# Moving the first routing stage (top-2 choice, rank matmuls, pair placement) into the third attention iteration, with PSUM waits and gpsimd work re-ordered

A Trainium2 kernel in raw Bass, reviewed for correctness before it was run.

## The reference

~~~python
import numpy as np
import jax
import jax.numpy as jnp
def _softmax(x, axis=-1):
    return jax.nn.softmax(x, axis=axis)
def _gelu(x):
    return jax.nn.gelu(x, approximate=True)
def _silu(x):
    return jax.nn.silu(x)
def _sigmoid(x):
    return jax.nn.sigmoid(x)
def _layernorm(x, axis=-1, eps=1e-05):
    m = jnp.mean(x, axis=axis, keepdims=True)
    v = jnp.var(x, axis=axis, keepdims=True)
    return (x - m) / jnp.sqrt(v + eps)
def _scatter_add(tgt, idx, src, axis=0):
    return tgt.at[idx].add(src)
def _segment_sum(src, seg, n):
    return jax.ops.segment_sum(src, seg, n)
kernel_name = 'mk_flamingo_gated_d1_seqx_r4_eba8a0'
def setup_inputs(seed: int=0):
    np.random.seed(seed)
    _w = jnp.asarray
    def _rec_inputs():
        import jax
        import jax.numpy as jnp
        _rk = jax.random.key(seed)
        x = -0.0005207 + 1.001 * jax.random.normal(jax.random.fold_in(_rk, 1), (2, 1024, 256), jnp.float32)
        _lenS = 1024 - jax.random.randint(jax.random.fold_in(_rk, 7), (2,), 0, max(1, 1024 // 4) + 1, jnp.int32)
        _lenS2 = 77 - jax.random.randint(jax.random.fold_in(_rk, 8), (2,), 0, max(1, 77 // 4) + 1, jnp.int32)
        _ctx_1024P = jax.random.normal(jax.random.fold_in(_rk, 11), (2, 16, 256), jnp.float32)
        _ctx_1024c = jax.random.dirichlet(jax.random.fold_in(_rk, 511), 0.3 * jnp.ones((16,), jnp.float32), (2, 77))
        _ctx_1024t = jnp.einsum('bsk,bkd->bsd', _ctx_1024c, _ctx_1024P)
        _ctx_1024t = _ctx_1024t * jax.lax.rsqrt(jnp.mean(jnp.square(_ctx_1024t)) + 1e-12) * 0.953939
        ctx_1024 = 4.13588e-05 + 0.999923 * (_ctx_1024t + 0.3 * jax.random.normal(jax.random.fold_in(_rk, 611), (2, 77, 256), jnp.float32))
        _g = jax.random.normal(jax.random.fold_in(_rk, 9001), (2, 1), jnp.float32)
        _g = jnp.sign(_g) * jnp.maximum(jnp.abs(_g), 1.0) + (_g == 0) * 1.0
        g_xattn = _g[0]
        g_ffn = _g[1]
        return (x, ctx_1024, g_xattn, g_ffn)
    x, ctx_1024, g_xattn, g_ffn = _rec_inputs()
    def _L0_xattn_setup():
        import jax, jax.numpy as jnp
        import numpy as np
        D_MODEL = 256
        N_HEADS = 16
        HEAD_DIM = D_MODEL // N_HEADS
        key = jax.random.key(seed)
        ks = jax.random.split(key, 10)
        B, Lq, Lkv = (4, 128, 512)
        s = 1.0 / np.sqrt(D_MODEL)
        return {'q': jax.random.normal(ks[0], (B, Lq, D_MODEL), jnp.float32), 'kv': jax.random.normal(ks[1], (B, Lkv, D_MODEL), jnp.float32), 'Wq': jax.random.normal(ks[2], (D_MODEL, D_MODEL), jnp.float32) * s, 'bq': jnp.zeros((D_MODEL,), jnp.float32), 'Wk': jax.random.normal(ks[3], (D_MODEL, D_MODEL), jnp.float32) * s, 'bk': jnp.zeros((D_MODEL,), jnp.float32), 'Wv': jax.random.normal(ks[4], (D_MODEL, D_MODEL), jnp.float32) * s, 'bv': jnp.zeros((D_MODEL,), jnp.float32), 'Wo': jax.random.normal(ks[5], (D_MODEL, D_MODEL), jnp.float32) * s, 'bo': jnp.zeros((D_MODEL,), jnp.float32)}
    _L0_xattn_all = _L0_xattn_setup()
    _L0_xattn_in = {k: v for k, v in _L0_xattn_all.items() if k in ('Wq', 'bq', 'Wk', 'bk', 'Wv', 'bv', 'Wo', 'bo')}
    del _L0_xattn_all
    def _L0_ffn_setup():
        import jax, jax.numpy as jnp
        import numpy as np
        D, H, E, K = (256, 256, 8, 2)
        def _moe(x, router_w, w_in, b_in, w_out, b_out):
            B, S, Dm = x.shape
            T = B * S
            x2 = x.reshape(T, Dm)
            logits = x2 @ router_w
            probs = jax.nn.softmax(logits, axis=-1)
            top_p, top_e = jax.lax.top_k(probs, K)
            flat_e = top_e.reshape(-1)
            flat_p = top_p.reshape(-1)
            tok = jnp.repeat(jnp.arange(T), K)
            order = jnp.argsort(flat_e)
            se, sp, st = (flat_e[order], flat_p[order], tok[order])
            xd = x2[st]
            N = xd.shape[0]
            h = jnp.zeros((N, H), x.dtype)
            for e in range(E):
                m = (se == e)[:, None]
                h = h + jnp.where(m, jax.nn.gelu(xd @ w_in[e] + b_in[e]), 0.0)
            y = jnp.zeros((N, Dm), x.dtype)
            for e in range(E):
                m = (se == e)[:, None]
                y = y + jnp.where(m, h @ w_out[e] + b_out[e], 0.0)
            y = y * sp[:, None]
            out = jnp.zeros((T, Dm), x.dtype).at[st].add(y)
            return out.reshape(B, S, Dm)
        key = jax.random.key(seed)
        ks = jax.random.split(key, 5)
        s = lambda k, shape, scale: jax.random.normal(k, shape, dtype=jnp.float32) * scale
        return {'input_batch': s(ks[0], (2, 128, D), 1.0), 'router_w': s(ks[1], (D, E), D ** (-0.5)), 'w_in': s(ks[2], (E, D, H), D ** (-0.5)), 'b_in': jnp.zeros((E, H), jnp.float32), 'w_out': s(ks[3], (E, H, D), H ** (-0.5)), 'b_out': jnp.zeros((E, D), jnp.float32)}
    _L0_ffn_all = _L0_ffn_setup()
    _L0_ffn_in = {k: v for k, v in _L0_ffn_all.items() if k in ('router_w', 'w_in', 'b_in', 'w_out', 'b_out')}
    del _L0_ffn_all
    return {'x': x, 'ctx_1024': ctx_1024, 'g_xattn': g_xattn, 'g_ffn': g_ffn, 'L0_xattn_Wq': _L0_xattn_in['Wq'], 'L0_xattn_bq': _L0_xattn_in['bq'], 'L0_xattn_Wk': _L0_xattn_in['Wk'], 'L0_xattn_bk': _L0_xattn_in['bk'], 'L0_xattn_Wv': _L0_xattn_in['Wv'], 'L0_xattn_bv': _L0_xattn_in['bv'], 'L0_xattn_Wo': _L0_xattn_in['Wo'], 'L0_xattn_bo': _L0_xattn_in['bo'], 'L0_ffn_router_w': _L0_ffn_in['router_w'], 'L0_ffn_w_in': _L0_ffn_in['w_in'], 'L0_ffn_b_in': _L0_ffn_in['b_in'], 'L0_ffn_w_out': _L0_ffn_in['w_out'], 'L0_ffn_b_out': _L0_ffn_in['b_out']}
def reference(x, ctx_1024, g_xattn, g_ffn, L0_xattn_Wq, L0_xattn_bq, L0_xattn_Wk, L0_xattn_bk, L0_xattn_Wv, L0_xattn_bv, L0_xattn_Wo, L0_xattn_bo, L0_ffn_router_w, L0_ffn_w_in, L0_ffn_b_in, L0_ffn_w_out, L0_ffn_b_out):
    import jax
    import jax.numpy as jnp
    def _L0_xattn_ref(q, kv, Wq, bq, Wk, bk, Wv, bv, Wo, bo):
        import jax, jax.numpy as jnp
        import numpy as np
        D_MODEL = 256
        N_HEADS = 16
        HEAD_DIM = D_MODEL // N_HEADS
        B, Lq, _ = q.shape
        Lkv = kv.shape[1]
        qh = (q @ Wq.T + bq).reshape(B, Lq, N_HEADS, HEAD_DIM)
        kh = (kv @ Wk.T + bk).reshape(B, Lkv, N_HEADS, HEAD_DIM)
        vh = (kv @ Wv.T + bv).reshape(B, Lkv, N_HEADS, HEAD_DIM)
        scale = 1.0 / np.sqrt(HEAD_DIM).astype(np.float32)
        scores = jnp.einsum('bqhd,bkhd->bhqk', qh, kh) * scale
        attn = jax.nn.softmax(scores, axis=-1)
        ctx = jnp.einsum('bhqk,bkhd->bqhd', attn, vh).reshape(B, Lq, D_MODEL)
        out = ctx @ Wo.T + bo
        return out
    def _L0_ffn_ref(input_batch, router_w, w_in, b_in, w_out, b_out):
        import jax, jax.numpy as jnp
        import numpy as np
        D, H, E, K = (256, 256, 8, 2)
        def _moe(x, router_w, w_in, b_in, w_out, b_out):
            B, S, Dm = x.shape
            T = B * S
            x2 = x.reshape(T, Dm)
            logits = x2 @ router_w
            probs = jax.nn.softmax(logits, axis=-1)
            top_p, top_e = jax.lax.top_k(probs, K)
            flat_e = top_e.reshape(-1)
            flat_p = top_p.reshape(-1)
            tok = jnp.repeat(jnp.arange(T), K)
            order = jnp.argsort(flat_e)
            se, sp, st = (flat_e[order], flat_p[order], tok[order])
            xd = x2[st]
            N = xd.shape[0]
            h = jnp.zeros((N, H), x.dtype)
            for e in range(E):
                m = (se == e)[:, None]
                h = h + jnp.where(m, jax.nn.gelu(xd @ w_in[e] + b_in[e]), 0.0)
            y = jnp.zeros((N, Dm), x.dtype)
            for e in range(E):
                m = (se == e)[:, None]
                y = y + jnp.where(m, h @ w_out[e] + b_out[e], 0.0)
            y = y * sp[:, None]
            out = jnp.zeros((T, Dm), x.dtype).at[st].add(y)
            return out.reshape(B, S, Dm)
        return _moe(input_batch, router_w, w_in, b_in, w_out, b_out)
    x = x + jnp.tanh(g_xattn[0]) * _L0_xattn_ref(_layernorm(x, axis=-1), ctx_1024, L0_xattn_Wq, L0_xattn_bq, L0_xattn_Wk, L0_xattn_bk, L0_xattn_Wv, L0_xattn_bv, L0_xattn_Wo, L0_xattn_bo)
    x = x + jnp.tanh(g_ffn[0]) * _L0_ffn_ref(_layernorm(x, axis=-1), L0_ffn_router_w, L0_ffn_w_in, L0_ffn_b_in, L0_ffn_w_out, L0_ffn_b_out)
    return x
_drawn_inputs = setup_inputs
def setup_inputs(seed=0):
    import zlib
    import numpy as np
    out = dict(_drawn_inputs(seed))
    spreads = {'L0_xattn_bq': (0.0, 0.268),
     'L0_xattn_bk': (0.0, 0.8),
     'L0_xattn_bv': (0.0, 0.1),
     'L0_xattn_bo': (0.0, 0.1),
     'L0_ffn_b_in': (0.0, 0.315),
     'L0_ffn_b_out': (0.0, 0.1)}
    factors = {}
    for name, (base, spread) in spreads.items():
        noise = np.random.default_rng([zlib.crc32(name.encode()), seed]).standard_normal(out[name].shape)
        drawn = base * np.exp(spread * noise) if base else spread * noise
        out[name] = jnp.asarray(drawn.astype(out[name].dtype))
    for name, factor in factors.items():
        out[name] = (out[name] * factor).astype(out[name].dtype)
    return out
~~~

## The kernel before

This version passed the check below.

Parts that the change does not touch are left out, as marked.

~~~python
from contextlib import ExitStack
import numpy as np
import concourse.bass as bass
from concourse import mybir
F32 = mybir.dt.float32
F32R = mybir.dt.float32r
F16 = mybir.dt.float16
I32 = mybir.dt.int32
U32 = mybir.dt.uint32
ALU = mybir.AluOpType
ACT = mybir.ActivationFunctionType
AX_X = mybir.AxisListType.X
P = 128
BATCH, SEQ, D = 2, 1024, 256
KV, NH, DH = 77, 16, 16
E, TOPK = 8, 2
TOK = BATCH * SEQ
TILES = TOK // P
BLK = 4
BLOCKS = TILES // BLK
BN = BLK * P
HH = NH // 2
LAST = 2 * BLOCKS - 1
HALF = HH * KV
CH = 5
XP = 3
REST = 2 * KV - P
PAD = 32 - REST
HT = TILES // BATCH
STAGES = [(0, 8), (8, 12), (12, 16)]
SIZE = [t1 - t0 for t0, t1 in STAGES]
GROUP = [0, 0, 1]
GT = [12, 4]
PAIRS = [GT[n] * P * TOPK for n in range(2)]
NT = [(PAIRS[n] - E) // P + E for n in range(2)]
JB = NT[0]
ALL = NT[0] + NT[1]
Q = TOPK * HT
SEGS = 3 * E
PACK = 8
WORDS = [-(-NT[n] // PACK) for n in range(2)]
LIST = WORDS[0] * PACK
XRING = 14
W = D + 1
XL = 8
HOLD = 15
REP = 12
YU = 5
YZ = 3
YC_AT = JB + 9
COMBINE_AT = JB + 7
YRING = 16
EPS = 1e-5
AFTER = {
# ... lines 55 to 96 left out
def build(nc, a, place):
    ctx = ExitStack()
    with ctx:
        early, late = ExitStack(), ExitStack()
        def sb(name, shape, dt, st=ctx):
            return st.enter_context(nc.sbuf_tensor(name, shape, dt))
        def sem(name):
            return ctx.enter_context(nc.semaphore(name))
# ... lines 105 to 215 left out
        def pair(name, n=2):
            return ctx.enter_context(nc.psum_tensor(name, [P, n, 512], F32))
# ... lines 218 to 224 left out
        slots = [nc.dram_tensor(f"slots{n}", [NT[n] * P, W], F32, kind="Internal").ap() for n in range(2)]
        y_rows = [nc.dram_tensor(f"y_rows{n}", [PAIRS[0] + NT[n] * P, D], F32, kind="Internal").ap()
# ... lines 227 to 249 left out
        z_ready, zT_ps, z_hi, z_lo = sem("z_ready"), sem("zT_ps"), sem("z_hi"), sem("z_lo")
        q_ps, q_hi, q_lo = sem("q_ps"), sem("q_hi"), sem("q_lo")
        sm_ps, sm_red, mT_ps, m_ready = sem("sm_ps"), sem("sm_red"), sem("mT_ps"), sem("m_ready")
        s_ps, exp_done, pv_ps, normed = sem("s_ps"), sem("exp_done"), sem("pv_ps"), sem("normed")
        den_ps, r_ready, c_hi, c_lo, o_ps = sem("den_ps"), sem("r_ready"), sem("c_hi"), sem("c_lo"), sem("o_ps")
        x1_ready, z2_ready, z2T_ps, z2T_ready = sem("x1_ready"), sem("z2_ready"), sem("z2T_ps"), sem("z2T_ready")
        lg_ps, lg_ready = sem("lg_ps"), sem("lg_ready")
        dif_ready, e_ready, m_done, rank_ps = sem("dif_ready"), sem("e_ready"), sem("m_done"), sem("rank_ps")
        rank_taken = sem("rank_taken")
        ex_ready = sem("ex_ready")
        xT_ps, x_hi, x_lo = sem("xT_ps"), sem("x_hi"), sem("x_lo")
# ... lines 261 to 284 left out
        def pz(b):
            return pG if b <= 1 else pM
        def m_slot(b, h):
            return (b + 1) % 2 if b else h
        def maxima(b, h):
            return b + 2 if b else h + 1
        def score_banks(n):
            return [pA[:, 0, :], pA[:, 1, :]] + ([pM[:, 0, :], pM[:, 1, :]] if n == LAST else
                                                 [pA[:, 2, :], pA[:, 3, :]])
        def den_bank(n):
            return pA[:, 1 if n == LAST else 3, :]
        def value_bank(n):
            return pM[:, 0, :] if n == LAST else pA[:, 2, :]
        def unit(blk, half):
            return (2 * blk + half) % 3
        block = ctx.enter_context(nc.Block())
        @block.sync
        def _(sp):
# ... lines 303 to 316 left out
            sp.dma_start(rw[:], a["router"].rearrange("(k p) e -> p k e", p=P)).then_inc(s_rw, 16)
            for b in range(2, BLOCKS):
                sp.dma_start(x_sb[:, b * BLK:(b + 1) * BLK, :], x_t[b]).then_inc(s_x[b], 16)
            for g in range(2):
# ... lines 321 to 327 left out
            for u in range(2 * E):
# ... lines 329 to 332 left out
                if u >= 2:
                    sp.wait_ge(stage_used, u - 1)
                w = a["w_out" if which else "w_in"]
                sp.dma_start(stage[:, u % 2, :].rearrange("p (k n) -> p k n", k=2),
                             w[e].rearrange("(k p) n -> p k n", p=P)).then_inc(s_stage[u % 2], 16)
# ... lines 338 to 341 left out
            def load_slots(j):
                n = int(j >= JB)
                l = j - n * JB
                if j == 0:
                    sp.wait_ge(s_ps, 2 * XP * BLOCKS)
                    rows_sent(0)
                if j == PACK:
# ... lines 349 to 384 left out
        def _(pool):
            step = [0]
            def link(ins):
                step[0] += 1
                ins.then_inc(pool_step, 1)
                pool.wait_ge(pool_step, step[0])
            def inv_std(which, n, src, done):
                pool.wait_ge(src, n + 1)
                if which or n >= 3:
# ... lines 394 to 417 left out
            def key_columns(b, part, dst, done):
# ... lines 419 to 422 left out
                for h in range(2):
                    nc.gpsimd.tensor_tensor(
                        dst[b][:, h, P:2 * P].rearrange("p (r c) -> p r c", c=32),
                        part[:, h, (b + 1) * KV - 32:(b + 1) * KV].unsqueeze(1).broadcast_to([P, 4, 32]),
                        c("mask_kr").rearrange("p (r c) -> p r c", c=32), ALU.mult).then_inc(done, 1)
            inv_std(0, 0, var1, rstd1)
            pool.wait_ge(wq_h, 1)
            nc.gpsimd.tensor_tensor(wq_lo[:].rearrange("p k n -> p (k n)"), stage[:, 0, :],
# ... lines 431 to 446 left out
            value_block(1)
            inv_std(0, 1, var1, rstd1)
            value_block(2)
            value_block(3)
# ... lines 451 to 453 left out
            for g in range(2):
# ... lines 455 to 461 left out
                if g == 0:
                    inv_std(0, 2, var1, rstd1)
            split_weights(0, 4)
            inv_std(0, 3, var1, rstd1)
            inv_std(1, 0, var2, rstd2)
            split_weights(4, 12)
            inv_std(1, 1, var2, rstd2)
            split_weights(12, 2 * E)
            def number_rows(s, k, h):
                t0, n = STAGES[s][0] % HT, SIZE[s] // 2
                pool.wait_ge(z2_ready, s + 2)
                if k:
                    pool.wait_ge(s_first[s][h], 16 * n)
                row = k * GT[GROUP[s]] + (0, 8, 0)[s] + h * n
                nc.gpsimd.tensor_copy(z2[int(s > 0)][:, t0 + h * n:t0 + (h + 1) * n, D:W],
                                      c("out_row")[:, row:row + n].unsqueeze(2)).then_inc(row_ready, 1)
            def send(s, k, t):
                q, h = k * SIZE[s] + t, 2 * t // SIZE[s]
                if q == 0:
                    pool.wait_ge(pos_ready, s + 1)
                    pool.wait_ge(s_fill[GROUP[s]], 16)
                if t % (SIZE[s] // 2) == 0:
                    pool.wait_ge(row_ready, 4 * s + 2 * k + h + 1)
                pool.indirect_dma_start(
                    out=slots[GROUP[s]], out_offset=bass.IndirectOffsetOnAxis(ap=pos_u[:, s, q:q + 1], axis=0),
                    in_=z2[int(s > 0)][:, STAGES[s][0] % HT + t, :], in_offset=None,
                ).then_inc(s_second[s] if k else s_first[s][h], 16)
            def scatter(j):
                pool.wait_ge(y_ready, j + 1)
                pool.wait_ge(dst_ready, j + 1)
                pool.indirect_dma_start(
                    out=y_rows[int(j >= JB)], out_offset=bass.IndirectOffsetOnAxis(ap=dst_i[:, j:j + 1], axis=0),
                    in_=y_sb[:, j % YRING, :], in_offset=None,
                ).then_inc(s_ys[j % YRING], 16)
            def send_stage(s):
                n = SIZE[s] // 2
                number_rows(s, 0, 0)
                number_rows(s, 0, 1)
                for t in range(SIZE[s]):
                    send(s, 0, t)
                    if s == 0 and t == 2:
                        inv_std(1, 2, var2, rstd2)
                for h in range(2):
                    number_rows(s, 1, h)
                    for t in range(h * n, (h + 1) * n):
                        send(s, 1, t)
                        if s == 0 and t == 1:
                            inv_std(1, 3, var2, rstd2)
            send_stage(0)
            send_stage(1)
            for j in range(HOLD):
                scatter(j)
            number_rows(2, 0, 0)
            number_rows(2, 0, 1)
            for i in range(TOPK * SIZE[2]):
                k, t = i // SIZE[2], i % SIZE[2]
                if k and t % 2 == 0:
                    number_rows(2, 1, t // 2)
                send(2, k, t)
                scatter(HOLD + i)
            for j in range(HOLD + TOPK * SIZE[2], ALL):
                scatter(j)
        @block.scalar
        def _(act):
            act.wait_ge(s_ctx, 16)
            ctx4 = ctxT.rearrange("p k (b n) -> p k b n", b=BATCH)
            for k in range(2):
                nc.scalar.activation(ctx_rep[:, k, :, 0:KV], ctx4[:, k, :, :], ACT.Copy)
                nc.scalar.activation(ctx_rep[:, k, :, KV:P], ctx4[:, k, :, 0:P - KV], ACT.Copy)
                for b in range(BATCH):
                    last = nc.scalar.activation(ctx_rep[:, k, b, P:2 * P].rearrange("p (r c) -> p r c", c=32),
                                                ctx4[:, k, b, KV - 32:KV].unsqueeze(1).broadcast_to([P, 4, 32]),
                                                ACT.Copy)
            last.then_inc(rep_ready, 1)
            act.wait_ge(s_wq, 16)
            nc.scalar.activation(wq_hi[:].rearrange("p k n -> p (k n)"), stage[:, 0, :], ACT.Copy).then_inc(wq_h, 1)
            def split_z(b):
                act.wait_ge(zT_ps, 2 * b + 2)
                if b >= 1:
                    act.wait_ge(q_ps, 2 * b)
# ... lines 542 to 549 left out
            def negate_max(b, h):
                act.wait_ge(mT_ps, maxima(b, h))
                src = pG if b == 0 and h == 0 else pM
                nc.scalar.activation(m_sb[:, m_slot(b, h), :], src[:, 0, :], ACT.Copy,
                                     scale=-1.0).then_inc(m_ready, 1)
# ... lines 555 to 561 left out
            def exp(b, s):
                h, t = s // XP, s % XP
                act.wait_ge(s_ps, 2 * XP * b + s + 1)
                if b >= 1 and t == 0:
                    act.wait_ge(pv_ps, 2 * (b - 1) + h + 1)
                at = (h * CH + 2 * t) * BN
                n = 1 if t == 2 else 2
                banks = pM[:] if 2 * b + h == LAST and t == 1 else pA[:, 2 * t % 4:2 * t % 4 + n, :]
                nc.scalar.activation(prob[:, at:at + n * BN].rearrange("p (a n) -> p a n", n=BN), banks,
                                     ACT.Exp).then_inc(exp_done, 1)
# ... lines 572 to 590 left out
            def norm2(b):
                act.wait_ge(rstd2, b + 1)
                if b == 0:
                    act.wait_ge(bst_used, 2)
                    act.wait_ge(ob_ready, 1)
                elif b == 2:
                    act.wait_ge(q_ps, 2 * BLOCKS)
                    act.wait_ge(zT_ps, 2 * BLOCKS)
                    act.wait_ge(s_ps, XP * BLOCKS)
                scaled(1, xs(b), z2_rows(b), z2_ready)
            def router_exp(n):
# ... lines 602 to 725 left out
        def _(dve):
# ... lines 727 to 757 left out
            def split_q(b, h):
                dve.wait_ge(q_hi, 2 * b + h + 1)
                u = unit(b, h)
                nc.vector.scalar_tensor_tensor(out=qT_lo[:, u, :], in0=pG[:, h, :], scalar=bcol[:, h:h + 1],
                                               in1=qT_hi[:, u, :].bitcast(F32), op0=ALU.add,
                                               op1=ALU.subtract).then_inc(q_lo, 1)
            def reduce_max(b, h, i):
                n = 8 * b + 4 * h + i
                if n == 0:
                    dve.wait_ge(m_zero, 2)
                elif i == 0 and (b == 0 or h == 0):
                    dve.wait_ge(mT_ps, b + 1)
                dst = mx[:, i, :].rearrange("p (r c) -> p r c", c=32)
# ... lines 771 to 792 left out
            def residual(b):
# ... lines 794 to 797 left out
                nc.vector.scalar_tensor_tensor(out=x4, in0=pG[:], scalar=tg[:, 0:1], in1=x4,
                                               op0=ALU.mult, op1=ALU.add).then_inc(x1_ready, 1)
            def stats2(b):
                dve.wait_ge(x1_ready, b + 1)
                if b >= 1:
                    dve.wait_ge(rstd2, b)
                stats(1, xs(b), var2)
            def take_logits(b):
                dve.wait_ge(lg_ps, b + 1)
                got = pL[b][:, 0, 0:BLK * REP * E].rearrange("p (t c) -> p t c", c=REP * E)
# ... lines 808 to 850 left out
            def by_e(t, n):
                return t[:, 0:E * SIZE[n]].rearrange("p (e t) -> p e t", e=E)
            def choose(n, k):
                s, t0, t1 = SIZE[n], STAGES[n][0], STAGES[n][1]
                if k == 0:
                    dve.wait_ge(lg_ready, n + 2)
                from_ = pr[:, 0:s, :] if k else lg[:, t0:t1, :]
                hot, top, t_ = (m1, m2)[k][:, 0:s, :], topl[:, k, t0:t1], tmp[:, 0:s, :]
                over = top.unsqueeze(2).broadcast_to([P, s, E])
# ... lines 860 to 864 left out
                if k == 0:
                    link(nc.vector.scalar_tensor_tensor(out=pr[:, 0:s, :], in0=hot, scalar=-3.0e38, in1=from_,
                                                        op0=ALU.mult, op1=ALU.add))
                else:
                    nc.vector.tensor_tensor(m16[:, 0:s, :], m1[:, 0:s, :], hot, ALU.add).then_inc(m_done, 1)
            def gates_start(n):
# ... lines 871 to 882 left out
            def count(n):
# ... lines 884 to 887 left out
                nc.vector.tensor_copy(by_e(cnt, n), ps[:, s * E:2 * s * E].rearrange("p (t e) -> p e t", e=E)
                                      ).then_inc(rank_taken, 1)
                dve.wait_ge(rank_taken, n + 1)
                link(nc.vector.tensor_tensor_scan(inc[:, 0:E * s], c(f"not_first_{s}"), cnt[:, 0:E * s], 0.0,
                                                  ALU.mult, ALU.add))
# ... lines 893 to 898 left out
            def segments(upto):
                link(nc.vector.tensor_tensor_scan(ends[:, 0:upto], c("ones_s")[:, 0:upto], seg[:, 0:upto], 0.0,
                                                  ALU.mult, ALU.add))
                link(nc.vector.tensor_tensor(starts[:, 0:upto], ends[:, 0:upto], seg[:, 0:upto], ALU.subtract))
            def count_first():
                got = count(0)
                nc.vector.tensor_copy(total[:], got)
# ... lines 906 to 921 left out
            def count_third():
# ... lines 923 to 925 left out
                segments(E)
            def place_pairs(n):
                s = SIZE[n]
                b_ = by_e(base, n)
                p_, g_ = pos3[:, 0:s, :], past[:, 0:s, :]
                if n == 1:
                    link(nc.vector.tensor_tensor(b_, up[:].unsqueeze(2).broadcast_to([P, E, s]), b_, ALU.add))
                else:
                    link(nc.vector.scalar_tensor_tensor(out=b_, in0=starts[:, 0:E].unsqueeze(2).broadcast_to([P, E, s]),
                                                        scalar=float(P), in1=b_, op0=ALU.mult, op1=ALU.add))
# ... lines 936 to 952 left out
            def experts(n, parts=range(4)):
# ... lines 954 to 959 left out
                if 0 in parts:
                    link(nc.vector.tensor_tensor(l_, c("iota_t")[0:1, j0:j1].unsqueeze(2).broadcast_to(over),
                                                 ends[0:1, 0:segs].unsqueeze(1).broadcast_to(over), ALU.is_ge))
                if 1 in parts and n == 1:
                    link(nc.vector.tensor_tensor(l_, l_, c("step")[0:1, :].unsqueeze(1).broadcast_to(over), ALU.mult))
                if 2 in parts:
# ... lines 966 to 972 left out
            for b in range(3):
                if b == 0:
                    reduce_max(0, 1, 0)
                    reduce_max(0, 1, 1)
                    split_z(1)
                    reduce_max(0, 1, 2)
                    reduce_max(0, 1, 3)
                    refine(0, 0)
                    stats1(2)
                elif b == 1:
                    split_c(0, 0)
                    split_c(0, 1)
                    stats1(3)
                    split_z(2)
                    residual(0)
                    stats2(0)
                    refine(1, 0)
                else:
                    residual(1)
                    stats2(1)
                    split_z(3)
                    refine(2, 0)
                normalise_attention(b, 0)
                split_q(b + 1, 0)
                if b == 2:
                    split_q(b + 1, 1)
                reduce_max(b + 1, 0, 0)
                reduce_max(b + 1, 0, 1)
                if b < 2:
                    split_q(b + 1, 1)
                reduce_max(b + 1, 0, 2)
                reduce_max(b + 1, 0, 3)
                if b:
                    split_c(b, 0)
                refine(b, 1)
                reduce_max(b + 1, 1, 0)
                normalise_attention(b, 1)
                reduce_max(b + 1, 1, 1)
                if b:
                    split_c(b, 1)
                    take_logits(b - 1)
                reduce_max(b + 1, 1, 2)
                reduce_max(b + 1, 1, 3)
                if b == 0:
                    output_bias()
            residual(2)
            choose(0, 0)
            choose(0, 1)
            count_first()
            place_pairs(0)
            refine(3, 0)
            normalise_attention(3, 0)
            stats2(2)
            refine(3, 1)
            normalise_attention(3, 1)
            split_c(3, 0)
            split_c(3, 1)
            experts(0)
            residual(3)
            stats2(3)
            take_logits(2)
            choose(1, 0)
            choose(1, 1)
            gates_start(0)
            count_second()
            place_pairs(1)
            def x_low(j):
                dve.wait_ge(x_hi, j + 1)
                nc.vector.tensor_tensor(xT_lo[:, j % 2, :], pS[:, 0, 0:D], xT_hi[:, j % 2, :].bitcast(F32),
                                        ALU.subtract).then_inc(x_lo, 1)
                nc.vector.tensor_copy(dst_i[:, j:j + 1], xg[:, j % XRING, D:W]).then_inc(dst_ready, 1)
            def h_low(j):
                dve.wait_ge(h_hi, j + 1)
                nc.vector.tensor_tensor(hT_lo[:, j % 2, :], pS[:, 1, 0:D], hT_hi[:, j % 2, :].bitcast(F32),
                                        ALU.subtract).then_inc(h_lo, 1)
            def combine(u, k):
                if k == 0:
                    dve.wait_ge(s_yc[u], 16 * TOPK)
                else:
                    dve.wait_ge(combined, u + 1)
                for t in (2 * u, 2 * u + 1):
                    last = nc.vector.scalar_tensor_tensor(
                        out=x_sb[:, t, :], in0=y_of(k, u)[:, t - 2 * u, :], scalar=ptop[:, k, t:t + 1],
# ... lines 1056 to 1059 left out
            for j in range(ALL + 2):
# ... lines 1061 to 1066 left out
                if j == AFTER["take"]:
                    take_logits(3)
                if j == AFTER["choose_0"]:
                    choose(2, 0)
                if j == AFTER["choose_1"]:
                    choose(2, 1)
                if j == AFTER["count"]:
                    count_third()
                if j == AFTER["place"]:
                    place_pairs(2)
                if j == AFTER["experts"]:
                    experts(2)
# ... lines 1079 to 1094 left out
        def _(pe):
# ... lines 1096 to 1113 left out
            for h in range(2):
                product(pS[:, h, 0:2 * KV], [(wk_sb[:, k, h * P:(h + 1) * P], ctxT[:, k, :])
                                             for k in range(2)]).then_inc(k_ps, 1)
            def keep_busy(out, w, n):
                for _ in range(n):
                    nc.tensor.matmul(out, w[:, 0:P], w[:, 0:BN], start=True, stop=True)
            wq_flat = wq_hi[:].rearrange("p k n -> p (k n)")
            wo_flat = wo_hi[:].rearrange("p k n -> p (k n)")
            def transpose_z(b):
                pe.wait_ge(z_ready, b + 1)
                if b == 0:
                    pe.wait_ge(s_cst, 16)
                else:
                    pe.wait_ge(m_ready, maxima(b - 1, 0))
                for k in range(2):
# ... lines 1129 to 1132 left out
            def make_q(b, h):
                pe.wait_ge(z_lo, 2 * b + 2)
                if b == 0:
                    pe.wait_ge(wq_ready, 1)
                elif b >= 2:
                    pe.wait_ge(x1_ready, b - 1)
                cols = slice(h * P, (h + 1) * P)
                product(pG[:, h, :], [(w[:, k, cols], z[:, k, :]) for k in range(2) for w, z in
                                      ((wq_hi, zT_hi), (wq_hi, zT_lo), (wq_lo, zT_hi))]).then_inc(q_ps, 1)
            def head_scores(b, h, i):
                n = 8 * b + 4 * h + i
                if i == 0:
                    pe.wait_ge(q_hi, 2 * b + h + 1)
                    if b < 2:
                        pe.wait_ge(kh_ready, 2)
                    else:
                        pe.wait_ge(k1_ready, 10)
                if b >= 1 and h == 0 and i == 0:
                    pe.wait_ge(*((m_ready, 2), (z_lo, 6), (z2T_ready, 2))[b - 1])
                for g in range(2):
# ... lines 1153 to 1157 left out
            def transpose_max(b, h):
                pe.wait_ge(sm_red, 16 * b + 8 * (h + 1))
                dst = pM
                if b == 0 and h == 0:
                    pe.wait_ge(q_lo, 2)
                    dst = pG
                for i in range(BLK):
# ... lines 1165 to 1170 left out
            def scores(b, h):
                n = 2 * b + h
                pe.wait_ge(q_lo, n + 1)
                if n == 0:
                    pe.wait_ge(cst_ready, 1)
                    pe.wait_ge(kl_ready, 8)
                    pe.wait_ge(v_raw, 4)
                else:
                    pe.wait_ge(exp_done, XP * n)
                    pe.wait_ge(*((normed, n) if n < LAST else (m_ready, maxima(b, h))))
                terms = score_terms(b, h)
                for t, (left, right) in enumerate(terms):
                    if t == len(terms) - 1:
                        pe.wait_ge(m_ready, maxima(b, h))
                    for q in range(4):
                        rows = slice(32 * q, 32 * q + 32)
                        ins = nc.tensor.matmul(score_banks(n)[q], left[rows, 0:P], right[rows, :],
                                               start=(t == 0), stop=(t == len(terms) - 1))
                        if t == len(terms) - 1 and q % 2 == 1:
                            ins.then_inc(s_ps, 1)
            def scores_rest(b, h):
                pe.wait_ge(exp_done, XP * (2 * b + h) + 1)
                product(pA[:, 0, :], [(left[:, P:2 * P], right) for left, right in score_terms(b, h)]).then_inc(s_ps, 1)
            def denominators(b, h):
                pe.wait_ge(exp_done, XP * (2 * b + h) + 2)
                for q in range(4):
                    nc.tensor.matmul(den_bank(2 * b + h)[32 * q:32 * q + 32, :], c("mask_vm"), chunk(h, q),
                                     start=True, stop=False, tile_position=(0, 32 * q))
            def denominators_rest(b, h):
                pe.wait_ge(exp_done, XP * (2 * b + h + 1))
                nc.tensor.matmul(den_bank(2 * b + h), c("mask_vr"), chunk(h, 4), start=False,
                                 stop=True).then_inc(den_ps, 1)
            def values(b, h):
                if b == 0 and h == 0:
                    pe.wait_ge(v_ready, 4)
                for q in range(4):
                    at = h * P + 32 * q
                    nc.tensor.matmul(value_bank(2 * b + h)[32 * q:32 * q + 32, :], vb[:, b // 2, 0, at:at + 32],
                                     chunk(h, q),
                                     start=True, stop=False, tile_position=(0, 32 * q))
            def values_rest(b, h):
                nc.tensor.matmul(value_bank(2 * b + h), vb[:, b // 2, 1, h * P:(h + 1) * P], chunk(h, 4),
                                 start=False, stop=True).then_inc(pv_ps, 1)
            def chunk(h, q):
                return prob[:, (h * CH + q) * BN:(h * CH + q + 1) * BN]
            def project(b, a):
                if a == 1:
                    pe.wait_ge(c_lo, 2 * b + 2)
                    if b == 0:
                        pe.wait_ge(ob_ready, 1)
                        pe.wait_ge(ones_ready, 1)
                        pe.wait_ge(q_lo, 4)
                    elif b < 3:
                        pe.wait_ge(q_lo, 2 * b + 4)
                    else:
                        pe.wait_ge(rank_taken, 1)
                        pe.wait_ge(x1_ready, 3)
                elif b in (1, 2):
                    pe.wait_ge(lg_ready, b)
                for i in (2 * a, 2 * a + 1):
                    t = slice(i * P, (i + 1) * P)
                    last = product(pG[:, a, (i % 2) * D:(i % 2 + 1) * D],
                                   [(z[:, k, t], w[:, k, :]) for k in range(2) for z, w in
                                    ((cT_hi, wo_hi), (cT_hi, wo_lo), (cT_lo, wo_hi))]
                                   + [(ones_a[:], obias[:])])
                if a == 0:
                    last.then_inc(o_ps, 1)
            def transpose_z2(b):
                pe.wait_ge(z2_ready, b + 1)
                pe.wait_ge(*((q_lo, 6), (z_lo, 8), (normed, 2 * BLOCKS), (x1_ready, 4))[b])
                for k in range(2):
                    for i in range(BLK):
                        last = nc.tensor.transpose(pZ2[b][:, k, i * P:(i + 1) * P],
                                                   z2_rows(b)[:, i, k * P:(k + 1) * P], ident)
                last.then_inc(z2T_ps, 1)
            def logits(b):
                pe.wait_ge(z2T_ready, b + 1)
                if b == 0:
                    pe.wait_ge(s_rw, 16)
                if b == 1:
                    pe.wait_ge(q_lo, 7)
                for i in range(BLK):
                    last = product(pL[b][:, 0, i * REP * E:(i + 1) * REP * E].rearrange("p (r e) -> p r e", e=E),
                                   [(z2T[:, k, i * P:(i + 1) * P],
                                     rw[:, k, :].unsqueeze(1).broadcast_to([P, REP, E])) for k in range(2)])
                last.then_inc(lg_ps, 1)
            def ranks(n):
                pe.wait_ge(m_done, n + 1)
                if n == 0:
                    pe.wait_ge(x1_ready, 3)
                if n == 1:
                    pe.wait_ge(normed, 2 * BLOCKS)
                w = SIZE[n] * E
                m = m16[:, 0:SIZE[n], :].rearrange("p t e -> p (t e)")
                nc.tensor.matmul(pR[n][:, 1, 0:w], tri16[:, 0, :], m, start=True, stop=True)
                nc.tensor.matmul(pR[n][:, 1, w:2 * w], tri16[:, 1, :], m, start=True,
                                 stop=True).then_inc(rank_ps, 1)
            def make_v(n):
                b, part = n // 2, n % 2
                if n == 0:
                    pe.wait_ge(rep_ready, 1)
                    pe.wait_ge(s_wv, 16)
                if n >= 2:
                    pe.wait_ge(v_raw, n - 1)
                product(pV[:, n % 2, 0:D], [(ctx_rep[:, kk, b, part * P:(part + 1) * P], wv_sb[:, kk, :])
                                            for kk in range(2)]).then_inc(v_ps, 1)
            transpose_z(0)
            make_v(0)
            make_v(1)
            make_q(0, 0)
            make_q(0, 1)
            head_scores(0, 0, 0)
            make_v(2)
            keep_busy(pS[:, 0, :], wq_flat, 5)
            head_scores(0, 0, 1)
            make_v(3)
            head_scores(0, 0, 2)
            head_scores(0, 0, 3)
            keep_busy(pS[:, 0, :], wq_flat, 3)
            transpose_max(0, 0)
            def output_bias():
                pe.wait_ge(s_wo, 16)
                pe.wait_ge(s_bias, 16)
                pe.wait_ge(q_lo, 4)
                product(pG[0:1, 0, 0:D], [(bcol[:, 4 + k:5 + k], stage[:, 1, k * D:(k + 1) * D])
                                          for k in range(2)]).then_inc(bo_ps, 1)
            for b in range(3):
                scores(b, 0)
                transpose_z(b + 1)
                if b == 0:
                    head_scores(0, 1, 0)
                scores_rest(b, 0)
                if b == 1:
                    project(0, 1)
                    project(0, 0)
                if b == 0:
                    head_scores(0, 1, 1)
                denominators(b, 0)
                if b == 0:
                    head_scores(0, 1, 2)
                denominators_rest(b, 0)
                if b == 0:
                    head_scores(0, 1, 3)
                values(b, 0)
                values_rest(b, 0)
                if b == 0:
                    transpose_max(0, 1)
                make_q(b + 1, 0)
                make_q(b + 1, 1)
                if b == 2:
                    transpose_z2(1)
                scores(b, 1)
                head_scores(b + 1, 0, 0)
                scores_rest(b, 1)
                head_scores(b + 1, 0, 1)
                denominators(b, 1)
                head_scores(b + 1, 0, 2)
                denominators_rest(b, 1)
                head_scores(b + 1, 0, 3)
                if b == 1:
                    transpose_z2(0)
                values(b, 1)
                head_scores(b + 1, 1, 0)
                values_rest(b, 1)
                if b:
                    logits(b - 1)
                    head_scores(b + 1, 1, 1)
                    head_scores(b + 1, 1, 2)
                    project(b, 1)
                    head_scores(b + 1, 1, 3)
                    project(b, 0)
                else:
                    head_scores(b + 1, 1, 1)
                    keep_busy(pA[:, 0, :], wq_flat, 2)
                    output_bias()
                    head_scores(b + 1, 1, 2)
                    keep_busy(pA[:, 0, :], wq_flat, 3)
                    head_scores(b + 1, 1, 3)
                    keep_busy(pA[:, 0, :], wq_flat, 3)
                transpose_max(b + 1, 1)
            scores(3, 0)
            scores_rest(3, 0)
            denominators(3, 0)
            scores(3, 1)
            ranks(0)
            denominators_rest(3, 0)
            values(3, 0)
            scores_rest(3, 1)
            values_rest(3, 0)
            denominators(3, 1)
            denominators_rest(3, 1)
            values(3, 1)
            values_rest(3, 1)
            keep_busy(pG[:, 0, :], wo_flat, 10)
            project(3, 1)
            project(3, 0)
            transpose_z2(2)
            logits(2)
            pe.wait_ge(stage_used, 2 * E)
            pe.wait_ge(bst_used, 2)
            keep_busy(pA[:, 3, :], w_hi[0], 8)
            ranks(1)
            transpose_z2(3)
            keep_busy(pA[:, 3, :], w_hi[0], 4)
            logits(3)
            keep_busy(pA[:, 3, :], w_hi[0], 16)
            def transpose_x(j):
                pe.wait_ge(s_xl[j % XL], 16 * (j // XL + 1))
                if j >= 1:
                    pe.wait_ge(x_lo, j)
                else:
                    pe.wait_ge(exp_done, 2 * XP * BLOCKS)
                for k in range(2):
                    last = nc.tensor.transpose(pS[:, 0, k * P:(k + 1) * P],
                                               xg[:, j % XRING, k * P:(k + 1) * P], ident)
# ... lines 1386 to 1402 left out
            def transpose_h(j):
                pe.wait_ge(h_ready, j + 1)
                if j == 0:
                    pe.wait_ge(rank_taken, 2)
                if j == 1:
                    keep_busy(pM[:, 1, :], w_hi[0], 4)
                if j >= 1:
                    pe.wait_ge(h_lo, j)
# ... lines 1411 to 1414 left out
            def second(j, e):
# ... lines 1416 to 1418 left out
                if j == 0:
                    pe.wait_ge(normed, 2 * BLOCKS)
                layer(pV[:, j % 2, 0:D], hT_hi[:, j % 2, :], hT_lo[:, j % 2, :], 1, e,
                      ones_b).then_inc(y_ps, 1)
# ... lines 1423 to 1425 left out
            for j in range(ALL + 2):
# ... lines 1427 to 1440 left out
                if j >= 2:
                    second(j - 2, expert[j - 2])
                if j == AFTER["ranks"]:
                    ranks(2)
def kernel(**inputs):
    import concourse.bacc as _bacc
# ... lines 1447 to 1453 left out
    arrays = {
# ... lines 1455 to 1461 left out
        "gates": np.ascontiguousarray(np.tile(np.concatenate(g, 1), (P, 1))),
# ... lines 1463 to 1468 left out
    aps = {n: nc.dram_tensor(f"in_{n}", v.shape, mybir.dt.from_np(v.dtype), kind="ExternalInput").ap()
           for n, v in arrays.items()}
    aps["out"] = nc.dram_tensor("out_0", (TOK, D), F32, kind="ExternalOutput").ap()
# ... lines 1472 to 1475 left out
~~~

## The change

Stage 0 of the expert routing covers tiles 0–7, whose router logits are available before the last attention block finishes. The change runs `choose(0, ·)`, `ranks(0)`, `count_first` and `place_pairs(0)` inside the `b == 2` iteration, and `logits(1)` and `take_logits(1)` earlier in it, so the gpsimd scatter of stage 0 starts earlier and the tail of attention no longer carries that chain. The rank matmuls use PSUM bank `pG[:, 1]` between the last query projection and `project(2, 1)`, so the waits on `q_lo`, `rank_taken` and `x1_ready` are redistributed. Filler matmuls cover the new TensorE gaps, and `stats2(2)` and the two `inv_std` calls move to fit the new timing.

~~~diff
--- before.py
+++ after.py
@@ -498,17 +498,16 @@
                 number_rows(s, 0, 0)
                 number_rows(s, 0, 1)
                 for t in range(SIZE[s]):
                     send(s, 0, t)
-                    if s == 0 and t == 2:
+                    if s == 0 and t == 5:
                         inv_std(1, 2, var2, rstd2)
                 for h in range(2):
                     number_rows(s, 1, h)
                     for t in range(h * n, (h + 1) * n):
                         send(s, 1, t)
-                        if s == 0 and t == 1:
-                            inv_std(1, 3, var2, rstd2)
             send_stage(0)
+            inv_std(1, 3, var2, rstd2)
             send_stage(1)
             for j in range(HOLD):
                 scatter(j)
             number_rows(2, 0, 0)
@@ -999,31 +998,35 @@
                 reduce_max(b + 1, 0, 0)
                 reduce_max(b + 1, 0, 1)
                 if b < 2:
                     split_q(b + 1, 1)
+                else:
+                    take_logits(1)
+                    choose(0, 0)
+                    choose(0, 1)
                 reduce_max(b + 1, 0, 2)
                 reduce_max(b + 1, 0, 3)
                 if b:
                     split_c(b, 0)
+                if b == 2:
+                    count_first()
+                    place_pairs(0)
                 refine(b, 1)
                 reduce_max(b + 1, 1, 0)
                 normalise_attention(b, 1)
                 reduce_max(b + 1, 1, 1)
                 if b:
                     split_c(b, 1)
-                    take_logits(b - 1)
+                if b == 1:
+                    take_logits(0)
                 reduce_max(b + 1, 1, 2)
                 reduce_max(b + 1, 1, 3)
                 if b == 0:
                     output_bias()
             residual(2)
-            choose(0, 0)
-            choose(0, 1)
-            count_first()
-            place_pairs(0)
+            stats2(2)
             refine(3, 0)
             normalise_attention(3, 0)
-            stats2(2)
             refine(3, 1)
             normalise_attention(3, 1)
             split_c(3, 0)
             split_c(3, 1)
@@ -1219,12 +1222,13 @@
                     if b == 0:
                         pe.wait_ge(ob_ready, 1)
                         pe.wait_ge(ones_ready, 1)
                         pe.wait_ge(q_lo, 4)
-                    elif b < 3:
-                        pe.wait_ge(q_lo, 2 * b + 4)
+                    elif b == 1:
+                        pe.wait_ge(q_lo, 6)
+                    elif b == 2:
+                        pe.wait_ge(rank_taken, 1)
                     else:
-                        pe.wait_ge(rank_taken, 1)
                         pe.wait_ge(x1_ready, 3)
                 elif b in (1, 2):
                     pe.wait_ge(lg_ready, b)
                 for i in (2 * a, 2 * a + 1):
@@ -1256,9 +1260,9 @@
                 last.then_inc(lg_ps, 1)
             def ranks(n):
                 pe.wait_ge(m_done, n + 1)
                 if n == 0:
-                    pe.wait_ge(x1_ready, 3)
+                    pe.wait_ge(q_lo, 2 * BLOCKS)
                 if n == 1:
                     pe.wait_ge(normed, 2 * BLOCKS)
                 w = SIZE[n] * E
                 m = m16[:, 0:SIZE[n], :].rearrange("p t e -> p (t e)")
@@ -1322,19 +1326,27 @@
                 scores(b, 1)
                 head_scores(b + 1, 0, 0)
                 scores_rest(b, 1)
                 head_scores(b + 1, 0, 1)
+                if b == 2:
+                    logits(1)
                 denominators(b, 1)
                 head_scores(b + 1, 0, 2)
                 denominators_rest(b, 1)
+                if b == 2:
+                    keep_busy(pA[:, 0, :], wo_flat, 4)
+                    ranks(0)
                 head_scores(b + 1, 0, 3)
                 if b == 1:
                     transpose_z2(0)
                 values(b, 1)
                 head_scores(b + 1, 1, 0)
                 values_rest(b, 1)
+                if b == 2:
+                    keep_busy(pA[:, 0, :], wo_flat, 20)
                 if b:
-                    logits(b - 1)
+                    if b == 1:
+                        logits(0)
                     head_scores(b + 1, 1, 1)
                     head_scores(b + 1, 1, 2)
                     project(b, 1)
                     head_scores(b + 1, 1, 3)
@@ -1351,9 +1363,8 @@
             scores(3, 0)
             scores_rest(3, 0)
             denominators(3, 0)
             scores(3, 1)
-            ranks(0)
             denominators_rest(3, 0)
             values(3, 0)
             scores_rest(3, 1)
             values_rest(3, 0)
~~~

## The check

The check is the build for the chip, then a run in the instruction-level simulator with its race detector on. The run must end, and the outputs must be finite and agree with the reference within bounds. The ways it can end:

A. it passes
B. a data race: two accesses to the same memory (SBUF, PSUM or DRAM) that nothing orders, a PSUM bank conflict among them
C. a semaphore race: a wait that different increments can meet, or an increment or clear that is not ordered with a wait and can change what the wait sees
D. deadlock or hang: instructions wait on each other for ever, whether the build finds the cycle, the simulator stops, or the run times out
E. NaN or inf turns up in an output or on the way
F. wrong values: finite, but they differ from the reference by more than the check allows
G. a read of memory that was never written or still holds another tile's data, or an access out of bounds
H. the build refuses the kernel: no space, an operand or instruction that the hardware rules do not allow, or a check of the builder such as low-precision accumulation
I. the chip stops the program with an error

## The review, before the run

The declarations and the ScalarE program are partly left out. Bank aliases are inferred from the waits: `pL[0]` and `pL[1]` sit in `pG[:, 0]`, and `pR[0][:, 1]` is `pG[:, 1]`.

**Deadlock, PE against DVE at b = 2.**
- `logits(1)` needs `q_lo` 7 and `z2T_ready` 2. `split_q(3, 0)` gives the first, and `head_scores(3, 0, 0)` already waited for the second.
- DVE runs `reduce_max(3,0,1)`, `take_logits(1)`, `choose(0,0)` and `choose(0,1)`. These need only PE work up to `logits(1)`.
- `ranks(0)` waits for `m_done` 1 and `q_lo` 8. Both come from DVE work that precedes `reduce_max(3,0,2)`, and `head_scores(3,0,2)` is issued before `ranks(0)`.
- `count_first` needs `rank_ps` 1. `project(2, 1)` needs `c_lo` 6 and `rank_taken` 1, and both precede `reduce_max(3,1,2)` on DVE. No cycle is visible.

**gpsimd.**
- `inv_std(1, 2)` after the sixth send needs `var2` 3 from `stats2(2)`, which follows `place_pairs(0)`, `residual(2)` and `rstd2` 2.
- `inv_std(1, 3)` after `send_stage(0)` needs `stats2(3)`, which waits for `rstd2` 3, already given. Stage 0 sends need only `z2_ready` 2 and `pos_ready` 1. This is safe.

**`pG[:, 0]` and `pG[:, 1]` at b = 2.**
- `logits(1)` writes bank 0 after `split_q(3, 0)` has read it.
- `project(2, 0)` waits for `lg_ready` 2, so `take_logits(1)` has finished.
- `ranks(0)` writes bank 1 after `q_lo` 8.
- `project(2, 1)` waits for `rank_taken` 1. Its `c_lo` 6 wait also lies after `place_pairs(0)` on DVE.
- `project(3, 1)` keeps `x1_ready` 3. Each of these is safe.

**New fillers on `pA[:, 0, :]`.** `denominators_rest(2, 1)` waits for `exp_done` 18, so the last exponential has read bank 0. Denominators use bank 3 and values use bank 2. These are safe, and `wo_hi` was already used by `project(0, ·)`.

**Counts and numerics.** `lg_ready`, `m_done`, `rank_ps`, `rank_taken` and `x1_ready` keep their totals and order. The arithmetic is unchanged.

**Least trusted place: the old filler `keep_busy(pG[:, 0, :], wo_flat, 10)` before `project(3, 1)`.** It overwrites `pG[:, 0]`, which holds the output of `project(2, 0)`. `residual(2)` reads that through `in0=pG[:]` on DVE.

Before the change, `ranks(0)` sat earlier in the PE stream and did `pe.wait_ge(x1_ready, 3)`. That ordered the filler behind `residual(2)`. Now `ranks(0)` waits for `pe.wait_ge(q_lo, 2 * BLOCKS)`. The remaining `x1_ready` 3 wait is inside `project(3, 1)`, after the filler.

Besides `q_lo` 7, which `q_lo` 8 covers, the PE waits between `project(2, 0)` and the filler are these:
- `sm_red` 64, from `reduce_max(3,1,3)`, which precedes `residual(2)` on DVE;
- `normed` 6, from `normalise_attention(2,1)`, also earlier;
- `q_lo` 8, earlier still;
- `m_ready` 5, from ScalarE after `transpose_max(3,1)`;
- `exp_done` 18 to 24, from ScalarE.

No wait for `normed` 7 occurs, because `scores(3, 1)` takes the `m_ready` branch as `LAST`. None of these is raised by DVE after `residual(2)`.

Only ScalarE could close the gap, by waiting for `normed` 7 or `rstd2` 3 before `exp(3, 1, 2)`. Its order is hidden. DVE takes `split_c(3, 0)` only after `normalise_attention(3, 1)`, which suggests the exponentials come first.

The filler probably runs long after `residual(2)` in time, so values would likely survive. A detector that asks for an ordering still sees a PE write against an unordered DVE read of one bank. The Trainium skill's PSUM page says such accesses must be semaphore-guarded by bank and quadrant, since the hardware does not arbitrate.

**Other doubt.** Routing scratch written earlier could overlay an `early` tensor.

Chances: A 0.29, B 0.58, C 0.02, D 0.04, E 0.01, F 0.03, G 0.01, H 0.01, I 0.01.

Forecast: B

## The result

The version failed with a data race.

~~~text
PsumBankConflict: PSUM bank conflict (core 0): PE WRITE(pG) and the earlier DVE READ(pG) both use PSUM bank 0, partitions 0-31, and nothing orders them: the earlier instruction is DVE instruction #221 and engine PE is only synchronized with DVE instructions through #220. Two engines may not access one 2048-byte PSUM bank within the same 32-partition quadrant at the same time, reads included and whether or not their bytes overlap (here partitions 0-127 on DVE and 0-127 on PE): the bank is one single-ported RAM per partition and the hardware does not arbitrate. On trn2 the NEFF runs to completion and NRT reports TRAINIUM_NC_ERROR_TYPE_PSUM_COLLISION (NRT_EXEC_COMPLETED_WITH_ERR, code 1004), a colliding read can return corrupted data and a colliding Activation or DVE write is mostly dropped; measured for every pairing of a PE write, an Activation read or write and a DVE read or write in one block, clean across quadrants and across banks. Order the two with a semaphore wait, or put them on different banks. (neuron-cc's scheduler fences such pairs, in a pass concourse does not run; Tile serializes the accesses to each PSUM bank.)
Prior Instruction I-2065 : DVE TensorScalarPtr wait:S[o_ps]>=3 out=[dt.float32@x_sb_set+2048:[[4096, 128], [1, 1024]]] in=[dt.float32@pG_set:[[1024, 128], [1, 1024]], dt.float32@tg_set:[[2, 128], [1, 1]], dt.float32@x_sb_set+2048:[[4096, 128], [1, 1024]]] op0=AluOpType.mult reverse0=False op1=AluOpType.add reverse1=False apply_transpose=False is_tensor_scalar_addr=False is_scalar_tensor_tensor=True is_tensor_tensor_scan=False negate_second_output=False  update:S[x1_ready]++1
Current Instruction I-3370 :  PE Matmult out=[dt.float32@pG_set:[[1024, 128], [1, 512]]] in=[dt.float32r@wo_hi_set:[[512, 128], [1, 512]], dt.float32r@wo_hi_set:[[512, 128], [1, 128]]] start_tensor_calc=True stop_tensor_calc=True tile_size=(128, 128) tile_position=(0, 0) 
~~~

## The repair

A later version passed the same check. Against the failing version:

~~~diff
--- before.py
+++ after.py
@@ -1366,18 +1366,19 @@
             scores(3, 1)
             denominators_rest(3, 0)
             values(3, 0)
             scores_rest(3, 1)
             values_rest(3, 0)
             denominators(3, 1)
             denominators_rest(3, 1)
             values(3, 1)
             values_rest(3, 1)
+            pe.wait_ge(x1_ready, 3)
             keep_busy(pG[:, 0, :], wo_flat, 10)
             project(3, 1)
             project(3, 0)
             transpose_z2(2)
             logits(2)
             pe.wait_ge(stage_used, 2 * E)
             pe.wait_ge(bst_used, 2)
             keep_busy(pA[:, 3, :], w_hi[0], 8)
             ranks(1)
~~~

## Why

The two instructions can be identified from the tool message.

- **The earlier read.** It is a DVE `scalar_tensor_tensor` that waits for `S[o_ps]>=3`, reads all 1024 columns of `pG`, updates `x_sb` from column 2048 and increments `x1_ready`. A block of `x_sb` holds `BLK * D` = 1024 columns, so 2048 is block 2. The instruction is `residual(2)`, with `in0=pG[:]`.
- **The current write.** It is a PE matmul with 512 columns of `wo_hi` as moving operand and 128 as weights, into the first bank of `pG`. That is `keep_busy(pG[:, 0, :], wo_flat, 10)`, the filler before `project(3, 1)`.

The change does not edit the filler; it removed a wait the filler relied on. In the passing version `ranks(0)` stood after `scores(3, 1)`, earlier in the PE stream than the filler, and executed `pe.wait_ge(x1_ready, 3)`. In the printed code only `residual(b)` raises `x1_ready`, once per block, so the value 3 means that `residual(2)` has finished reading `pG`. PE's matmuls run in program order, so every matmul after `ranks(0)` was ordered behind that read.

The change moves `ranks(0)` into the `b == 2` trip and gives it `pe.wait_ge(q_lo, 2 * BLOCKS)`. The old wait could not have moved with it. There, `ranks(0)` precedes `project(2, 0)` on PE, and `residual(2)` needs `o_ps` 3 from `project(2, 0)`, so PE would have waited for itself. The wait therefore needed a new place. The only `x1_ready` 3 wait still in that part of the PE stream is inside `project(3, 1)`, one call after the filler.

Between `project(2, 0)` and the filler, the latest DVE event PE learns of is `sm_red` 64. `transpose_max(3, 1)` waits for 16·3 + 8·2 = 64, completed by `reduce_max(3, 1, 3)`. In the DVE code the next call is `residual(2)`. This fits "only synchronized with DVE instructions through #220" against #221 for the read, though the message does not name #220. The other waits (`normed` 6, `q_lo` 7 and 8) concern earlier DVE work. `m_ready` and `exp_done` come from ScalarE, and the tool's verdict shows they carry no later DVE progress.

The repair is one line, `pe.wait_ge(x1_ready, 3)` directly before the filler. It restores the lost edge, so the filler and everything behind it start only after the read. This cures the hazard and does not merely silence the check. It closes no cycle: the wait printed for `residual(2)` is `o_ps` 3, which `project(2, 0)` raises earlier on PE, and the repaired version runs to its end. The `x1_ready` 3 wait in `project(3, 1)` is now redundant. Deleting the filler or pointing it at a free bank would also remove this conflict (not run).

The rest of the change is not at fault: the gpsimd moves, the earlier `logits(1)` and `choose(0, ·)` inside the loop, the new fillers on `pA[:, 0, :]`, and the waits of `project(2, 1)`. The repair leaves all of them as they are and passes.

The evidence does not settle whether the two accesses overlap in time. PE still runs both score sets and the value products of block 3 before the filler, so the read probably ends long before. The tool reports a missing order, not an observed overlap.

## On a chip

If the filler reached bank 0 of `pG` while `residual(2)` was still reading it, the chip would raise the collision error (status 1004) and the read could return wrong data. If the filler ran first, it would replace the projection with products of `wo_hi`. This rests on the Trainium skill's PSUM page, the code and the tool message; no run shows that the timing would bring the two together.

## The review in hindsight

The review was right, and it named both instructions the tool later printed. The deciding step was to follow the wait that the change removed instead of only the code it added: "Before the change, `ranks(0)` sat earlier in the PE stream and did `pe.wait_ge(x1_ready, 3)`. That ordered the filler behind `residual(2)`."

It then listed the printed PE waits between `project(2, 0)` and the filler, by semaphore and value. It placed each DVE producer before `residual(2)`, and noted that `scores(3, 1)` takes the `m_ready` branch, so `normed` 7 is not awaited in that stretch.

The doubt it kept was a path through ScalarE, whose program is partly left out. It argued from the place of `split_c(3, 0)` on DVE that such a path was unlikely, and the result confirmed there is none. No flaw that bears on the forecast shows; its line on the stage 0 sends leaves out their `s_fill`, `row_ready` and `s_first` waits.

## What to carry to other kernels

When a helper that contains a wait is moved earlier or has its wait replaced, list everything later on the same engine that depended on that wait, including untouched lines. Filler matmuls need the same check as real work: they write a PSUM bank, and another engine's earlier read of that bank must be ordered before them. A wait inside the next real consumer does not protect a filler placed in front of it. A long gap in time is not an order either.
